# A change to a kernel

A Trainium2 kernel in Tile for eight cores. Each change is traced through the code before it is run; then its result is given, and at the end why.

## The inputs

From the reference program:

~~~python
kernel_name = 'mk_xattn_ffn_d1_seqx_r4_626ebd'
~~~

The reference program's inputs, by name, type and shape, before any split over the cores:

~~~text
x: bfloat16 [2, 512, 512]
ctx_512: bfloat16 [2, 1024, 128]
L0_xattn_Wq: bfloat16 [2048, 512]
L0_xattn_w_kc_q: bfloat16 [16, 128, 384]
L0_xattn_w_kc_kv: bfloat16 [16, 128, 128]
L0_xattn_W_qr: bfloat16 [16, 384, 64]
L0_xattn_W_kr: bfloat16 [16, 128, 64]
L0_xattn_Wo: bfloat16 [512, 2048]
L0_ffn_gate_w: bfloat16 [2048, 512]
L0_ffn_gate_b: bfloat16 [2048]
L0_ffn_val_w: bfloat16 [2048, 512]
L0_ffn_val_b: bfloat16 [2048]
L0_ffn_out_w: bfloat16 [512, 2048]
L0_ffn_out_b: bfloat16 [512]
~~~

## The kernel

This version passes the check below.

~~~python
import ml_dtypes
import numpy as np
import concourse.bass as bass
import concourse.tile as tile
from concourse import mybir
from concourse.libnrt import PhysicalAddress, logical_to_physical_core_id
from concourse.kernels.custom_comms.operand import get_peer_info
BF = mybir.dt.bfloat16
F8 = mybir.dt.float8e4
F32 = mybir.dt.float32
OP = mybir.AluOpType
AF = mybir.ActivationFunctionType
AX = mybir.AxisListType
ET = mybir.EngineType
HS = ("core_b", "hbm")
ALL = ("core_a", "core_b", "hbm")
ZLO = 1e-20
ZHI = 1e30
GE = (ET.PE, ET.DVE, ET.Activation, ET.Pool, ET.SP)
MAGIC = 12582912.0
GROUP = [list(range(8))]
def input_shard_spec():
    return {
        "x": ("core_a", None, None),
        "ctx_512": ("core_a", None, None),
        "L0_xattn_Wq": (HS, None),
        "L0_xattn_w_kc_q": (HS, None, None),
        "L0_xattn_w_kc_kv": (HS, None, None),
        "L0_xattn_W_qr": (HS, None, None),
        "L0_xattn_W_kr": (HS, None, None),
        "L0_xattn_Wo": (None, HS),
        "L0_ffn_gate_w": (ALL, None),
        "L0_ffn_val_w": (ALL, None),
        "L0_ffn_out_w": (None, ALL),
    }
def _q_tables():
    inv = (1.0 / 10000.0 ** (np.arange(0, 384, 2, dtype=np.float32) / np.float32(384))).astype(np.float32)
    f = np.arange(512, dtype=np.float32)[:, None] * inv[None, :]
    sin = np.repeat(np.sin(f), 2, axis=-1).T
    cos = np.repeat(np.cos(f), 2, axis=-1).T
    sp = np.concatenate([sin[192:], -sin[:192]], axis=0)
    t = np.stack([cos.reshape(3, 128, 512), sp.reshape(3, 128, 512)])
    return np.ascontiguousarray(t.transpose(2, 1, 0, 3)).astype(ml_dtypes.bfloat16)
def _kv_tables():
    inv = (1.0 / 10000.0 ** (np.arange(0, 128, 2, dtype=np.float32) / np.float32(128))).astype(np.float32)
    f = np.arange(1024, dtype=np.float32)[:, None] * inv[None, :]
    sin = np.repeat(np.sin(f), 2, axis=-1)
    cos = np.repeat(np.cos(f), 2, axis=-1)
    sg = np.concatenate([-sin[:, :64], sin[:, 64:]], axis=1)
    t = np.stack([cos, sg]).reshape(2, 128, 8, 128)
    return np.ascontiguousarray(t.transpose(1, 0, 2, 3)).astype(ml_dtypes.bfloat16)
def _route(arm, r):
    lg = arm.logical - arm.logical % 8 + r
    pa = PhysicalAddress.from_phys(logical_to_physical_core_id(lg, arm.node_id_4), node_id=arm.node_id_4)
    return get_peer_info(arm.pa, pa)
def _some_engines(mask, n, start):
    bits = [i for i in range(16) if mask >> i & 1]
    return sum(1 << bits[(start + k) % len(bits)] for k in range(n))
def kernel(tc: tile.TileContext, ins: dict, outs: list) -> None:
    nc = tc.nc
    V, A, T, G, SP = nc.vector, nc.scalar, nc.tensor, nc.gpsimd, nc.sync
    out = outs[0]
    qtab_d = nc.inline_tensor(_q_tables(), name="qtab")
    kvtab_d = nc.inline_tensor(_kv_tables(), name="kvtab")
    ident_d = nc.inline_tensor(np.eye(128).astype(ml_dtypes.bfloat16), name="identc")
    with (
        tc.tile_pool(name="w", bufs=1) as W,
        tc.tile_pool(name="work", bufs=2) as K,
        tc.tile_pool(name="ptp", bufs=4) as PTP,
        tc.tile_pool(name="ps_s", bufs=3, space=bass.MemoryType.PSUM) as PS,
        tc.tile_pool(name="ps_a", bufs=1, space=bass.MemoryType.PSUM) as PA,
        tc.tile_pool(name="ps_c", bufs=3, space=bass.MemoryType.PSUM) as PC,
        tc.manual_schedule(engines={ET.PE, ET.DVE, ET.Activation, ET.SP, ET.Pool}),
    ):
        xt = W.tile([128, 4, 512], BF, name="xt", tag="e6")
        xr = ins["x"][0, :, :].rearrange("(t p) d -> p t d", p=128)
        ident = W.tile([128, 128], BF, name="ident")
        wq = W.tile([128, 4, 512], BF, name="wq", tag="e7")
        wqs = ins["L0_xattn_Wq"][:, :].rearrange("(h p) d -> p h d", p=128)
        wqr = W.tile([128, 4, 3, 64], BF, name="wqr")
        wkr = W.tile([128, 4, 64], BF, name="wkr")
        wkcq = W.tile([128, 4, 384], BF, name="wkcq", tag="e9")
        wkcqs = ins["L0_xattn_w_kc_q"][:, :, :].rearrange("h k q -> k h q")
        ctx = W.tile([128, 8, 128], BF, name="ctx")
        kvtab = W.tile([128, 2, 8, 128], BF, name="kvtab_s", tag="e8")
        qtab = W.tile([128, 3, 2, 512], BF, name="qtab_s", tag="e1")
        SP.dma_start(out=xt[:, 0, :], in_=xr[:, 0, :])
        A.dma_start(out=xt[:, 1, :], in_=xr[:, 1, :])
        SP.dma_start(out=wq[:, 0, :], in_=wqs[:, 0, :])
        A.dma_start(out=ident[:], in_=ident_d[:])
        SP.dma_start(out=xt[:, 2, :], in_=xr[:, 2, :])
        A.dma_start(out=xt[:, 3, :], in_=xr[:, 3, :])
        SP.dma_start(out=ctx[:], in_=ins["ctx_512"][0, :, :].rearrange("(p b) d -> p b d", p=128))
        SP.dma_start(out=wqr[:], in_=ins["L0_xattn_W_qr"][:, :, :].rearrange("h (p c) r -> p h c r", c=3))
        SP.dma_start(out=wkr[:], in_=ins["L0_xattn_W_kr"][:, :, :].rearrange("h d r -> d h r"))
        SP.dma_start(out=kvtab[:], in_=kvtab_d[:])
        SP.dma_start(out=wkcq[:, 0, :], in_=wkcqs[:, 0, :])
        for c in range(3):
            SP.dma_start(out=qtab[:, c, :, :], in_=qtab_d[:, c, :, :])
        SP.dma_start(out=wq[:, 1:4, :], in_=wqs[:, 1:4, :])
        SP.dma_start(out=wkcq[:, 1:4, :], in_=wkcqs[:, 1:4, :])
        wgv = W.tile([128, 2, 2, 512], BF, name="wgv", tag="e2")
        for i, n in enumerate(("L0_ffn_gate_w", "L0_ffn_val_w")):
            SP.dma_start(out=wgv[:, i, :, :], in_=ins[n][:, :].rearrange("(j p) d -> p j d", p=128))
        wout = W.tile([128, 4, 256], BF, name="wout")
        SP.dma_start(out=wout[:], in_=ins["L0_ffn_out_w"][:, :].rearrange("(o p) h -> p o h", p=128))
        wkv = W.tile([128, 4, 128], BF, name="wkv")
        SP.dma_start(out=wkv[:], in_=ins["L0_xattn_w_kc_kv"][:, :, :].rearrange("h k d -> k h d"))
        wo = W.tile([128, 4, 512], BF, name="wo")
        SP.dma_start(out=wo[:], in_=ins["L0_xattn_Wo"][:, :].rearrange("(o p) h -> p o h", p=128))
        pid = SP.partition_id()
        grp = SP.snap(pid % 4)
        xown = W.tile([128, 512], BF, name="xown")
        SP.dma_start(out=xown[:], in_=ins["x"][0, bass.ds(grp * 128, 128), :])
        gbr = W.tile([128, 1024], BF, name="gbr")
        vb = W.tile([128, 1024], BF, name="vb")
        vbr = W.tile([128, 1024], BF, name="vbr")
        ob = W.tile([128, 512], BF, name="ob")
        SP.dma_start(out=ob[:], in_=ins["L0_ffn_out_b"][:].unsqueeze(0).partition_broadcast(128))
        SP.dma_start(out=gbr[:], in_=ins["L0_ffn_gate_b"][1024:2048].unsqueeze(0).partition_broadcast(128))
        SP.dma_start(out=vbr[:], in_=ins["L0_ffn_val_b"][1024:2048].unsqueeze(0).partition_broadcast(128))
        SP.dma_start(out=vb[:], in_=ins["L0_ffn_val_b"][0:1024].unsqueeze(0).partition_broadcast(128))
        negh = W.tile([128, 4], F32, name="negh")
        V.memset(negh[:], -0.5)
        onesf = W.tile([128, 128], F32, name="onesf")
        V.memset(onesf[:], 1.0)
        c128 = W.tile([128, 1], F32, name="c128")
        V.memset(c128[:], 128.0 / 127.0)
        wz = W.tile([128, 512], BF, name="wz")
        V.memset(wz[:], 0.0)
        kvr = W.tile([128, 8, 136], BF, name="kvr")
        G.memset(kvr[:, :, 128:129], 1.0)
        dum = W.tile([128, 1], F32, name="dum")
        A.activation(out=dum[:], in_=negh[:, 0:1], func=AF.Exp)
        def psc(dt=F32):
            return PC.tile([128, 512] if dt == F32 else [128, 1024], dt, tag="c", name="psc")
        def warm(n, m=512, pool=None):
            if pool is None:
                wp = PA.tile([128, 512], F32, tag="av", name="wp")
            else:
                wp = PS.tile([128, 512], F32, tag="sc", name="wp")
            for _ in range(n):
                T.matmul(wp[:, 0:m], lhsT=wz[:, 0:128], rhs=wz[:, 0:m], start=True, stop=True)
        def a4(ap, a=4):
            return ap.rearrange("p (a b) -> p a b", a=a)
        def ecopy(eng, dst, srct):
            if eng is A:
                A.copy(out=dst, in_=srct)
            else:
                V.tensor_copy(out=dst, in_=srct)
        wqc = W.tile([128, 4, 512], BF, name="wqc", tag="e5")
        wqT = W.tile([128, 4, 512], BF, name="wqT")
        wqrT = W.tile([128, 2, 448], BF, name="wqrT")
        wkrT = W.tile([128, 2, 128], BF, name="wkrT")
        wfold = W.tile([128, 4, 6, 128], BF, name="wfold")
        woT = W.tile([128, 4, 512], BF, name="woT")
        vo = W.tile([128, 2052], BF, name="vo")
        wom = W.tile([128, 4], F32, name="wom")
        wob = W.tile([128, 4], BF, name="wob")
        starts = [0, 128, 256, 192, 320, 64]
        def wq_tr(h, eng=None):
            pt = psc(BF)
            for d in range(4):
                T.transpose(pt[:, d * 128 : (d + 1) * 128], wqc[:, h, d * 128 : (d + 1) * 128], ident[:])
            if eng is V:
                V.tensor_copy(out=wqT[:, :, h * 128 : (h + 1) * 128], in_=a4(pt[:, 0:512]))
            else:
                A.copy(out=wqT[:, :, h * 128 : (h + 1) * 128], in_=a4(pt[:, 0:512]))
        def rope_tr(p, eng):
            pt = psc(BF)
            for c in range(3):
                for j in range(2):
                    T.transpose(
                        pt[64 * j : 64 * j + 64, c * 128 : (c + 1) * 128], wqr[:, 2 * p + j, c, :], ident[:]
                    )
            T.transpose(
                pt[:, 384:512], wkr[:, 2 * p : 2 * p + 2, :].rearrange("p h r -> p (h r)"), ident[:]
            )
            ecopy(eng, wqrT[:, p, 0:384].rearrange("p (a c) -> p c a", c=3), a4(pt[:, 0:384], 3))
            ecopy(eng, wkrT[:, p, :], pt[:, 384:512])
            V.tensor_copy(out=wqrT[:, p, 384:448], in_=wqrT[:, p, 0:64])
        def fold(h, eng):
            lo = 64 * (h % 2)
            for part in range(2):
                pf = psc()
                for c in range(3):
                    s0 = starts[part * 3 + c]
                    T.matmul(
                        pf[:, c * 128 : (c + 1) * 128],
                        lhsT=wqrT[lo : lo + 64, h // 2, s0 : s0 + 128],
                        rhs=wkrT[lo : lo + 64, h // 2, :], start=True, stop=True,
                    )
                dst = wfold[:, h, part * 3 : part * 3 + 3, :]
                if eng is A:
                    A.copy(out=dst, in_=a4(pf[:, 0:384], 3))
                else:
                    V.tensor_copy(out=dst, in_=a4(pf[:, 0:384], 3))
        def vo_tr(h):
            pt = psc(BF)
            for o in range(4):
                T.transpose(pt[:, o * 128 : (o + 1) * 128], wo[:, o, h * 128 : (h + 1) * 128], ident[:])
            hs = slice(h, h + 1)
            A.activation(out=woT[:, h, :], in_=pt[:, 0:512], func=AF.Identity, accum_out=wom[:, hs])
            V.tensor_scalar(out=wob[:, hs], in0=wom[:, hs], scalar1=1.0 / 512, scalar2=None, op0=OP.mult)
            V.tensor_scalar(out=wom[:, hs], in0=wom[:, hs], scalar1=-1.0 / 512, scalar2=None, op0=OP.mult)
            V.tensor_scalar(out=woT[:, h, :], in0=woT[:, h, :], scalar1=wom[:, hs], scalar2=None, op0=OP.add)
        def vo_mm(h, eng):
            pf = psc()
            T.matmul(pf[:], lhsT=wkv[:, h, :], rhs=woT[:, h, :], start=True, stop=True)
            ecopy(eng, vo[:, h * 512 : (h + 1) * 512], pf[:])
        def vo_mean():
            pf = PS.tile([128, 512], F32, tag="sc", name="pvm")
            for h in range(4):
                T.matmul(pf[:, h : h + 1], lhsT=wkv[:, h, :], rhs=wob[:, h : h + 1], start=True, stop=True)
            V.tensor_copy(out=vo[:, 2048:2052], in_=pf[:, 0:4])
        mvx = W.tile([128, 2], F32, name="mvx")
        ones2 = W.tile([128, 256], BF, name="ones2")
        nmT = W.tile([128, 128], BF, name="nmT")
        nm2 = W.tile([128, 2], BF, name="nm2")
        def x_stat():
            st = K.tile([128, 6], F32, name="st")
            V.bn_stats(out=st[:], in_=xown[:])
            V.bn_aggr(out=mvx[:], in_=st[:])
            V.tensor_scalar(out=nm2[:, 0:1], in0=mvx[:, 0:1], scalar1=-1.0, scalar2=None, op0=OP.mult)
            V.scalar_tensor_tensor(
                out=nm2[:, 1:2], in0=mvx[:, 0:1], scalar=-1.0, in1=nm2[:, 0:1], op0=OP.mult, op1=OP.subtract
            )
        def fall_zero():
            for f in range(2):
                G.memset(fall[f][:], 0.0)
        def x_row():
            pn = psc(BF)
            T.transpose(pn[0:2, 0:128], nm2[:], ident[:])
            V.tensor_copy(out=nmT[0:2, :], in_=pn[0:2, 0:128])
        lnT = W.tile([128, 4, 512], BF, name="lnT", tag="f1")
        qpT = W.tile([128, 4, 512], BF, name="qpT")
        st_q = {}
        def qhk(h):
            pq = psc()
            for d in range(4):
                T.matmul(
                    pq[:], lhsT=wqT[:, d, h * 128 : (h + 1) * 128], rhs=lnT[:, d, :], start=d == 0, stop=d == 3
                )
            qT = K.tile([128, 512], BF, name="qT")
            A.copy(out=qT[:], in_=pq[:])
            st_q["qT"] = qT
            st_q["u"] = K.tile([128, 3, 2, 512], BF, name="u")
        def qbig(h, c):
            pb = psc()
            T.matmul(pb[:], lhsT=wkcq[:, h, c * 128 : (c + 1) * 128], rhs=st_q["qT"][:], start=True, stop=True)
            qb = K.tile([128, 512], BF, name="qb", tag="qT" if c == 2 else "qb")
            A.copy(out=qb[:], in_=pb[:])
            for k in range(2):
                V.tensor_tensor(out=st_q["u"][:, c, k, :], in0=qb[:], in1=qtab[:, c, k, :], op=OP.mult)
        def qrot(h, cs):
            if 0 in cs:
                st_q["pq2"] = psc()
            pq2 = st_q["pq2"]
            for c in cs:
                for k in range(2):
                    T.matmul(
                        pq2[:], lhsT=wfold[:, h, k * 3 + c, :], rhs=st_q["u"][:, c, k, :],
                        start=k + c == 0, stop=k + c == 3,
                    )
            if 2 in cs:
                V.tensor_tensor(out=qpT[:, h, :], in0=pq2[:], in1=rbc[:], op=OP.mult)
        mv = W.tile([128, 4, 2], F32, name="mv")
        ve = W.tile([128, 4], F32, name="ve")
        rstd = W.tile([128, 4], F32, name="rstd")
        rbc = W.tile([128, 512], F32, name="rbc")
        def ln_stats(t):
            st = K.tile([128, 6], F32, name="st")
            V.bn_stats(out=st[:], in_=xt[:, t, :])
            V.bn_aggr(out=mv[:, t, :], in_=st[:])
        def ln_rstd():
            V.tensor_scalar(out=ve[:], in0=mv[:, :, 1], scalar1=1e-5, scalar2=None, op0=OP.add)
            G.tensor_tensor(out=rstd[:], in0=ve[:], in1=negh[:], op=OP.pow)
        rhl = W.tile([128, 2, 4], BF, name="rhl")
        def ln_split():
            V.tensor_copy(out=rhl[:, 0, :], in_=rstd[:])
            V.tensor_tensor(out=rhl[:, 1, :], in0=rstd[:], in1=rhl[:, 0, :], op=OP.subtract)
        def ln_bcast():
            pr = st_q["pr"] = PA.tile([128, 512], F32, tag="av", name="pr")
            for t in range(4):
                for k in range(2):
                    T.matmul(
                        pr[:, t * 128 : (t + 1) * 128], lhsT=rhl[:, k, t : t + 1].broadcast_to([128, 128]),
                        rhs=ident[:], start=k == 0, stop=k == 1,
                    )
        def x_tr(t):
            pt = psc(BF)
            for d in range(4):
                T.transpose(pt[:, d * 128 : (d + 1) * 128], xt[:, t, d * 128 : (d + 1) * 128], ident[:])
            A.copy(out=lnT[:, :, t * 128 : (t + 1) * 128], in_=a4(pt[:, 0:512]))
        pq0 = PS.tile([128, 512], F32, tag="sc", name="pq0")
        def qhk0(t):
            for d in range(4):
                T.matmul(
                    pq0[:, t * 128 : (t + 1) * 128], lhsT=wqT[:, d, 0:128], rhs=lnT[:, d, t * 128 : (t + 1) * 128],
                    start=d == 0, stop=d == 3,
                )
        ln_stats(0)
        ln_stats(1)
        stw = K.tile([128, 6], F32, name="st")
        mvw = W.tile([128, 2], F32, name="mvw")
        V.bn_stats(out=stw[:], in_=wq[:, 0, :])
        V.bn_aggr(out=mvw[:], in_=stw[:])
        V.tensor_scalar(out=wqc[:, 0, :], in0=wq[:, 0, :], scalar1=mvw[:, 0:1], scalar2=None, op0=OP.subtract)
        ln_stats(2)
        ln_stats(3)
        ln_rstd()
        kt = W.tile([128, 8, 128], BF, name="kt")
        kc = W.tile([128, 8, 128], BF, name="kc")
        G.tensor_tensor(out=kt[:, :, 0:64], in0=ctx[:, :, 64:128], in1=kvtab[:, 1, :, 0:64], op=OP.mult)
        fall = [W.tile([128, 8, 256], BF, name="fall%d" % f) for f in range(2)]
        warm(6)
        x_tr(0)
        x_tr(1)
        warm(1)
        x_tr(2)
        wq_tr(0)
        x_tr(3)
        warm(1)
        for t in range(4):
            qhk0(t)
        st_q["qT"] = K.tile([128, 512], BF, name="qT")
        st_q["u"] = K.tile([128, 3, 2, 512], BF, name="u")
        A.copy(out=st_q["qT"][:], in_=pq0[:])
        V.tensor_tensor(out=kt[:, :, 64:128], in0=ctx[:, :, 0:64], in1=kvtab[:, 1, :, 64:128], op=OP.mult)
        V.tensor_tensor(out=kc[:], in0=ctx[:], in1=kvtab[:, 0, :, :], op=OP.mult)
        ln_split()
        rope_tr(0, A)
        warm(1)
        V.tensor_tensor(out=kvr[:, :, 0:128], in0=kc[:], in1=kt[:], op=OP.add)
        kvrT = W.tile([128, 1024], BF, name="kvrT")
        qbig(0, 0)
        qbig(0, 1)
        qbig(0, 2)
        ln_bcast()
        fold(0, A)
        pk = PS.tile([128, 1024], BF, tag="sc", name="pk")
        for b in range(8):
            T.transpose(pk[:, b * 128 : (b + 1) * 128], kvr[:, b, 0:128], ident[:])
        A.copy(out=kvrT[:, 0:512], in_=pk[:, 0:512])
        A.copy(out=rbc[:], in_=st_q["pr"][:])
        mvh = W.tile([128, 4, 2], F32, name="mvh")
        def wq_mean(h):
            st = K.tile([128, 6], F32, name="st")
            V.bn_stats(out=st[:], in_=wq[:, h, :])
            V.bn_aggr(out=mvh[:, h, :], in_=st[:])
        def wq_sub(h, eng):
            eng.tensor_scalar(out=wqc[:, h, :], in0=wq[:, h, :], scalar1=mvh[:, h, 0:1], scalar2=None, op0=OP.subtract)
        def wq_center(h, eng):
            wq_mean(h)
            wq_sub(h, eng)
        wq_mean(1)
        qrot(0, (0, 1))
        qrot(0, (2,))
        wq_sub(1, V)
        A.copy(out=kvrT[:, 512:1024], in_=pk[:, 512:1024])
        rope_tr(1, A)
        wq_center(2, G)
        hlT = W.tile([128, 256], BF, name="hlT")
        G.memset(ones2[:], 1.0)
        G.memset(nmT[:], 0.0)
        G.memset(hlT[:], 0.0)
        wsrc = (wgv[:, 0, :, :], wgv[:, 1, :, :], wout[:, :, :])
        asum = W.tile([128, 3], F32, name="asum")
        hp = W.tile([128, 3], F32, name="hp")
        hn = W.tile([128, 3], F32, name="hn")
        gsc = W.tile([128, 3], F32, name="gsc")
        wgvT = W.tile([128, 2, 4, 256], BF, name="wgvT")
        woutT = W.tile([128, 2, 512], BF, name="woutT")
        wgvA = [W.tile([128, 8, 4, 256], BF, name="wgvA%d" % i) for i in range(2)]
        woutA = W.tile([128, 8, 2, 512], BF, name="woutA")
        def gam_sum(i, eng):
            if eng is A:
                junk = K.tile([128, 1024], BF, name="junk", tag="ka")
                A.activation(
                    out=junk[:], in_=wsrc[i].rearrange("p a b -> p (a b)"), func=AF.Abs,
                    accum_out=asum[:, i : i + 1],
                )
                return
            V.tensor_reduce(
                out=asum[:, i : i + 1], in_=wsrc[i].rearrange("p a b -> p (a b)"), axis=AX.X, op=OP.add,
                apply_absolute_value=True,
            )
        gall = W.tile([16, 8, 3], F32, name="gall")
        def gam_send():
            pg = psc()
            T.matmul(pg[0:16, 0:3], lhsT=onesf[:, 0:16], rhs=asum[:], start=True, stop=True)
            gs = W.tile([16, 3], F32, name="gs")
            V.tensor_copy(out=gs[:], in_=pg[0:16, 0:3])
            with tc.collective(replica_groups=GROUP, shared_outs=[gall[:]], sems=1) as cc:
                inc = cc.remote_dma_broadcast_einops(
                    gall[:], gs[:], remote_sem=cc.sems[0], repeat="R p f -> S p R f"
                )
                cc.wait_inc(cc.sems[0], inc, acquire=[gall[:]])
        def gam_get():
            pg2 = psc()
            T.matmul(
                pg2[:, 0:24], lhsT=onesf[0:16, :], rhs=gall[:].rearrange("p a b -> p (a b)"), start=True, stop=True
            )
            gam = W.tile([128, 3], F32, name="gam")
            V.tensor_reduce(out=gam[:], in_=pg2[:, 0:24].rearrange("p (r f) -> p f r", f=3), axis=AX.X, op=OP.add)
            V.tensor_scalar(
                out=gam[:], in0=gam[:], scalar1=1.0 / (16 * 2048 * 512), scalar2=1e-5, op0=OP.mult, op1=OP.max
            )
            V.tensor_scalar(out=hp[:], in0=gam[:], scalar1=0.5, scalar2=None, op0=OP.mult)
            V.tensor_scalar(out=hn[:], in0=gam[:], scalar1=-0.5, scalar2=None, op0=OP.mult)
            V.tensor_scalar(out=gsc[:], in0=gam[:], scalar1=1.0 / 127.0, scalar2=None, op0=OP.mult)
        st_w = {}
        def tern_q(i):
            sf = wsrc[i].rearrange("p a b -> p (a b)")
            lo = K.tile([128, 1024], BF, name="tlo", tag="ka")
            hi = K.tile([128, 1024], BF, name="thi", tag="kc")
            qw = K.tile([128, 1024], BF, name="qw", tag="kb")
            V.tensor_scalar(out=lo[:], in0=sf, scalar1=hn[:, i : i + 1], scalar2=None, op0=OP.is_lt)
            V.tensor_scalar(out=hi[:], in0=sf, scalar1=hp[:, i : i + 1], scalar2=None, op0=OP.is_gt)
            V.tensor_tensor(out=qw[:], in0=hi[:], in1=lo[:], op=OP.subtract)
            st_w[i] = qw
        def tern_t(i, eng):
            qw = st_w[i]
            pt = psc(BF) if i < 2 else PA.tile([128, 1024], BF, tag="av", name="pt2")
            if i < 2:
                for d in range(4):
                    for j in range(2):
                        T.transpose(
                            pt[:, d * 256 + j * 128 : d * 256 + (j + 1) * 128],
                            qw[:, j * 512 + d * 128 : j * 512 + (d + 1) * 128], ident[:],
                        )
                ecopy(eng, wgvT[:, i, :, :].rearrange("p a b -> p (a b)"), pt[:])
            else:
                for j in range(2):
                    for o in range(4):
                        T.transpose(
                            pt[:, j * 512 + o * 128 : j * 512 + (o + 1) * 128],
                            qw[:, o * 256 + j * 128 : o * 256 + (j + 1) * 128], ident[:],
                        )
                st_w["pt2"] = pt
        def tern_e2(j):
            A.copy(out=woutT[:, j, :], in_=st_w["pt2"][:, 512 * j : 512 * j + 512])
        ctxA = W.tile([128, 4, 3, 128], BF, name="ctxA")
        ctxB = W.tile([128, 512], BF, name="ctxB")
        zA = W.tile([128, 3, 4], F32, name="zA")
        st_a = {}
        def S(h, lb):
            sc = PS.tile([128, 512], F32, tag="sc", name="sc")
            T.matmul(sc[:], lhsT=kvrT[:, lb * 128 : (lb + 1) * 128], rhs=qpT[:, h, :], start=True, stop=True)
            pe = PTP.tile([128, 512], BF, name="pe")
            A.activation(out=pe[:], in_=sc[:], func=AF.Exp)
            st_a[lb] = pe
        def AV(h, lb):
            if lb == 0:
                st_a["av"] = PA.tile([128, 4, 256], F32, tag="av", name="av")
            av = st_a["av"]
            for sb in range(4):
                T.matmul(
                    av[:, sb, 0:129], lhsT=st_a[lb][:, sb * 128 : (sb + 1) * 128], rhs=kvr[:, lb, 0:129],
                    start=lb == 0 and sb % 2 == 0, stop=lb == 7 and sb % 2 == 1,
                )
        def norm(h):
            av = st_a["av"]
            rz = K.tile([128, 4], F32, name="rz")
            V.reciprocal(out=rz[:], in_=av[:, :, 128])
            if h == 3:
                guard(av[:, :, 128], 4, "b")
            cn = K.tile([128, 4, 128], BF, name="cn")
            for f in range(2) if h == 3 else [slice(0, 4)]:
                fs = slice(2 * f, 2 * f + 2) if h == 3 else f
                n = 2 if h == 3 else 4
                V.tensor_tensor(
                    out=cn[:, fs, :], in0=av[:, fs, 0:128],
                    in1=rz[:, fs].unsqueeze(2).broadcast_to([128, n, 128]), op=OP.mult,
                )
            if h < 3:
                V.tensor_copy(out=zA[:, h, :], in_=av[:, :, 128])
            st_a["cn"] = cn
        def cn_tr(h):
            pt = psc(BF)
            for sb in range(4):
                T.transpose(pt[:, sb * 128 : (sb + 1) * 128], st_a["cn"][:, sb, :], ident[:])
            V.tensor_copy(out=ctxA[:, :, h, :], in_=a4(pt[:, 0:512]))
        def run(fs):
            for f in fs:
                f[0](*f[1:])
        rcA = W.tile([128, 4, 3, 128], BF, name="rcA")
        rcB = W.tile([128, 4, 128], BF, name="rcB")
        voA = []
        st_c = {}
        w0v = wgvA[0][:].rearrange("p r b c -> p r (b c)")
        w1v = wgvA[1][:].rearrange("p r b c -> p r (b c)")
        wov = woutA[:].rearrange("p r a b -> p r (a b)")
        def open_group():
            voA.extend(W.tile([128, 2052], BF, name="voA%d" % g, tag=t) for g, t in enumerate(("e6", "e7", "e5", "e8")))
            st_c["cm"] = tc.collective(
                replica_groups=GROUP, shared_outs=[rcA[:], rcB[:], w0v, w1v, wov] + [v[:] for v in voA], sems=10, stream="p"
            )
            st_c["cc"] = st_c["cm"].__enter__()
        def group_send(i, srcf, dstf, local=False):
            cc = st_c["cc"]
            for arm in tc.SwitchCoreId([ET.Pool], n=128):
                r = arm.logical % 8
                base = r - r % 4
                trs = []
                for j in range(4):
                    if local and j == r % 4:
                        continue
                    pi = _route(arm, base + j)
                    n = 5 if local else 4
                    trs.append(
                        bass.RemoteDMATransfer(
                            dma_engine_mask=_some_engines(pi.peer_dma_mask, n, n * ((j - r - 1) % 4)),
                            srcs=[srcf(j)],
                            dsts=[bass.Dst(dstf(r % 4), rid=pi.peer_routing_id, pnc=pi.peer_pid,
                                           write_sem=cc.sems[i].sem)],
                        )
                    )
                cc.remote_dma_fused(trs, local_sem=cc.sems[6 + i])
                if local:
                    G.tensor_copy(out=dstf(r % 4), in_=srcf(r % 4))
        def wcast(i, dst, srct):
            cc = st_c["cc"]
            cc.remote_dma_broadcast_einops(
                dst, srct, remote_sem=cc.sems[3 + i], repeat="R p f -> S p R f",
                local_sem=cc.sems[9] if i == 0 else None,
            )
        def w_send(i):
            wcast(i, (w0v, w1v)[i], wgvT[:, i, :, :].rearrange("p b c -> p (b c)"))
        def vo_send():
            open_group()
            group_send(
                0, lambda j: vo[:], lambda g: voA[g][:], True
            )
        zst = {}
        def guard(z, n, tag):
            c1 = W.tile([128, n], F32, name="zc1" + tag)
            c2 = W.tile([128, n], F32, name="zc2" + tag)
            zcn = W.tile([128, 1], F32, name="zcn" + tag)
            V.tensor_scalar(out=c1[:], in0=z, scalar1=ZLO, scalar2=None, op0=OP.is_ge)
            V.scalar_tensor_tensor(
                out=c2[:], in0=z, scalar=ZHI, in1=c1[:], op0=OP.is_le, op1=OP.mult, accum_out=zcn[:]
            )
            zst[tag] = zcn
        def flag(tag, eng):
            pz = PS.tile([128, 512], F32, tag="sc", name="pz") if tag == "b" else psc()
            T.matmul(pz[0:1, 0:1], lhsT=zst[tag][:], rhs=onesf[:, 0:1], start=True, stop=True)
            zi = W.tile([1, 1], mybir.dt.int32, name="zi" + tag)
            ecopy(eng, zi[:], pz[0:1, 0:1])
            zst[tag] = zi
        def fallback(off, qs, dst, bank):
            bb = bank[:].bitcast(BF)
            m2 = K.tile([128, 2], F32, name="m2")
            nm = K.tile([128, 1], F32, name="nm")
            for f in range(2):
                T.matmul(bank[:], lhsT=qs, rhs=kvrT[:, 512 * f : 512 * f + 512], start=True, stop=True)
                V.tensor_reduce(out=m2[:, f : f + 1], in_=bank[:], axis=AX.X, op=OP.max)
            V.tensor_reduce(out=nm[:], in_=m2[:], axis=AX.X, op=OP.max)
            V.tensor_scalar(out=nm[:], in0=nm[:], scalar1=-1.0, scalar2=None, op0=OP.mult)
            pf = K.tile([128, 1024], BF, name="pf", tag="u")
            for f in range(2):
                T.matmul(bank[:], lhsT=qs, rhs=kvrT[:, 512 * f : 512 * f + 512], start=True, stop=True)
                A.activation(out=pf[:, 512 * f : 512 * f + 512], in_=bank[:], func=AF.Exp, bias=nm[:])
            for lb in range(8):
                T.transpose(bb[:, lb * 128 : (lb + 1) * 128], pf[:, lb * 128 : (lb + 1) * 128], ident[:])
            pfT = K.tile([128, 1024], BF, name="pfT", tag="u")
            V.tensor_copy(out=pfT[:], in_=bb)
            for lb in range(8):
                T.matmul(
                    bank[:, 0:129], lhsT=pfT[:, lb * 128 : (lb + 1) * 128], rhs=kvr[:, lb, 0:129],
                    start=lb == 0, stop=lb == 7,
                )
            rzf = K.tile([128, 1], F32, name="rzf")
            V.reciprocal(out=rzf[:], in_=bank[:, 128:129])
            cnf = K.tile([128, 128], BF, name="cnf")
            V.tensor_scalar(out=cnf[:], in0=bank[:, 0:128], scalar1=rzf[:], scalar2=None, op0=OP.mult)
            T.transpose(bb[:, 0:128], cnf[:], ident[:])
            V.tensor_copy(out=dst, in_=bb[:, 0:128])
        def redo(tag, full, hs):
            good = nc.values_load(zst[tag][0:1, 0:1], engines=GE, min_val=0, max_val=full)
            with tc.If(good < full):
                bank = PS.tile([128, 512], F32, tag="sc", name="fb") if tag == "b" else PC.tile([128, 512], F32, tag="c", name="fb")
                with tc.For_i(0, 4, 1) as it:
                    off = it * 128
                    for h in hs:
                        if h == 3:
                            dst = ctxB[:, bass.ds(off, 128)]
                        else:
                            dst = ctxA[:].rearrange("p a b c -> p (a b c)")[:, bass.ds(it * 384 + h * 128, 128)]
                        fallback(off, qpT[:, h, bass.ds(off, 128)], dst, bank)
        def guard_a():
            guard(zA[:].rearrange("p a b -> p (a b)"), 12, "a")
        def send_a():
            redo("a", 1536, (0, 1, 2))
            group_send(
                1, lambda j: ctxA[:, j, :, :].rearrange("p a b -> p (a b)"),
                lambda g: rcA[:, g, :, :].rearrange("p a b -> p (a b)"),
            )
        xs = []
        def xs_init():
            xs.extend((psc(), psc()))
            for f in range(2):
                T.matmul(xs[f][:, 0:256], lhsT=ident[:], rhs=xown[:, 256 * f : 256 * f + 256], start=True, stop=False)
                T.matmul(xs[f][:, 0:256], lhsT=nmT[:], rhs=ones2[:, 0:256], start=False, stop=False)
        fills = {
            0: {2: [(wq_tr, 1, V), (gam_sum, 0, V), (gam_sum, 1, V)],
                3: [(fold, 1, V)], 8: [(gam_sum, 2, A), (wq_center, 3, G)], 9: [(wq_tr, 2), (gam_send,), (vo_tr, 0), (fall_zero,)]},
            1: {2: [(fold, 2, V)], 3: [(vo_mm, 0, V), (vo_tr, 1)], 4: [(vo_tr, 2)], 5: [(vo_mm, 1, A), (x_stat,)],
                6: [(vo_tr, 3)], 7: [(vo_mm, 2, V), (wq_tr, 3)],
                8: [(x_row,), (vo_mm, 3, V), (vo_mean,), (vo_send,)], 9: [(gam_get,)]},
            2: {2: [(fold, 3, V), (tern_q, 0)], 5: [(tern_t, 0, V), (w_send, 0)]},
            3: {2: [(guard_a,)], 3: [(xs_init,), (flag, "a", V)], 4: [(send_a,), (tern_q, 1)], 6: [(tern_q, 2)], 8: [(tern_t, 1, A)] },
        }
        for h in range(4):
            def fill(k):
                run(fills[h].get(k, []))
            more = h < 3
            for lb in range(3):
                S(h, lb)
            if 0 < h < 3:
                qhk(h + 1)
            if h == 3:
                cn_tr(2)
            fill(2)
            AV(h, 0)
            S(h, 3)
            if h == 0:
                qhk(1)
            fill(3)
            if 0 < h < 3:
                qbig(h + 1, 0)
            AV(h, 1)
            S(h, 4)
            fill(4)
            if more:
                qbig(h + 1, min(h, 1))
            AV(h, 2)
            S(h, 5)
            if 0 < h < 3:
                cn_tr(h - 1)
            fill(5)
            if more:
                qbig(h + 1, 1 + min(h, 1))
            AV(h, 3)
            S(h, 6)
            fill(6)
            if h == 0:
                qbig(1, 2)
            elif more:
                qrot(h + 1, (0,))
            AV(h, 4)
            S(h, 7)
            fill(7)
            if more:
                qrot(h + 1, ((0, 1), (1,), (1, 2))[h])
            AV(h, 5)
            if h < 2:
                qrot(h + 1, (2,))
            fill(8)
            AV(h, 6)
            fill(9)
            AV(h, 7)
            norm(h)
        gbb = W.tile([128, 1024], BF, name="gbb", tag="e9")
        SP.dma_start(out=gbb[:], in_=ins["L0_ffn_gate_b"][0:1024].unsqueeze(0).partition_broadcast(128))
        def xs_mm(g, h, fs=(0, 1)):
            for f in fs:
                T.matmul(
                    xs[f][:, 0:256], lhsT=rcA[:, g, h, :] if h < 3 else rcB[:, g, :],
                    rhs=voA[g][:, h * 512 + 256 * f : h * 512 + 256 * f + 256],
                    start=False, stop=g == 3 and h == 3,
                )
        def xm_mm(g, h):
            T.matmul(
                pmn[:, 0:1], lhsT=rcA[:, g, h, :] if h < 3 else rcB[:, g, :],
                rhs=voA[g][:, 2048 + h : 2049 + h], start=g + h == 0, stop=g == 3 and h == 3,
            )
        cc = st_c["cc"]
        cc.wait_inc(cc.sems[0], 15, acquire=[v[:] for v in voA])
        cc.wait_inc(cc.sems[1], 16, acquire=[rcA[:]])
        order = [(g, h) for g in range(4) for h in range(3)]
        def xs_next(n):
            for _ in range(n):
                xs_mm(*order.pop(0))
        def ctx_tr(f):
            pt = PS.tile([128, 1024], BF, tag="sc", name="pt3")
            for k in range(2):
                T.transpose(pt[:, k * 128 : (k + 1) * 128], st_a["cn"][:, 2 * f + k, :], ident[:])
            ecopy(A, ctxB[:, 256 * f : 256 * f + 256], pt[:, 0:256])
        xs_next(3)
        flag("b", A)
        ctx_tr(0)
        xs_next(1)
        ctx_tr(1)
        redo("b", 512, (3,))
        group_send(2, lambda j: ctxB[:, j * 128 : (j + 1) * 128], lambda g: rcB[:, g, :])
        w_send(1)
        xs_next(8)
        cc.wait_inc(cc.sems[2], 16, acquire=[rcB[:]])
        for f in range(2):
            for g in range(4):
                xs_mm(g, 3, (f,))
        A.activation(out=dum[:], in_=negh[:, 0:1], func=AF.Silu)
        ve2 = W.tile([128, 1], F32, name="ve2")
        rs2 = W.tile([128, 1], F32, name="rs2")
        sqj = K.tile([128, 512], BF, name="sqj", tag="qb")
        v2h = W.tile([128, 2], F32, name="v2h")
        mxh = W.tile([128, 2], F32, name="mxh")
        for f in range(2):
            V.tensor_reduce(
                out=mxh[:, f : f + 1], in_=xs[f][:, 0:256], axis=AX.X, op=OP.max, apply_absolute_value=True
            )
            A.activation(
                out=sqj[:, 256 * f : 256 * f + 256], in_=xs[f][:, 0:256], func=AF.Square, scale=512.0**-0.5,
                accum_out=v2h[:, f : f + 1],
            )
        mx = W.tile([128, 1], F32, name="mx")
        V.tensor_scalar(
            out=mx[:], in0=mxh[:, 0:1], scalar1=mxh[:, 1:2], scalar2=1e-5 * 1e-5**0.5, op0=OP.max, op1=OP.max
        )
        imx = W.tile([128, 1], F32, name="imx")
        V.reciprocal(out=imx[:], in_=mx[:])
        mt = W.tile([128, 1], F32, name="mt")
        tern_t(2, None)
        pmn = PS.tile([128, 512], F32, tag="sc", name="pmn")
        for g in range(4):
            for h in range(4):
                xm_mm(g, h)
        warm(5, pool=PS)
        xq = W.tile([128, 512], BF, name="xq")
        xq1 = W.tile([128, 512], F32, name="xq1", tag="e4")
        xqT = W.tile([128, 4, 128], BF, name="xqT")
        xb = W.tile([128, 512], F32, name="xb", tag="e8")
        sls = [slice(0, 256), slice(256, 512)]
        A.activation(
            out=xq1[:, sls[1]], in_=xs[1][:, 0:256], func=AF.Relu, scale=imx[:], bias=c128[:]
        )
        xps = [slice(0, 128), slice(128, 256)]
        V.tensor_scalar(
            out=xq1[:, sls[0]], in0=xs[0][:, 0:256], scalar1=imx[:], scalar2=127.0, op0=OP.mult, op1=OP.mult
        )
        for sl in xps:
            V.tensor_scalar(
                out=xq1[:, sl], in0=xq1[:, sl], scalar1=127.0, scalar2=MAGIC, op0=OP.min, op1=OP.add
            )
        for sl in xps:
            V.tensor_scalar(
                out=xq[:, sl], in0=xq1[:, sl], scalar1=MAGIC - 128.0, scalar2=MAGIC, op0=OP.max, op1=OP.subtract
            )
        V.tensor_scalar(
            out=xq1[:, sls[1]], in0=xq1[:, sls[1]], scalar1=127.0, scalar2=255.0, op0=OP.mult, op1=OP.min
        )
        for d in range(2):
            ptd = psc(BF) if d == 0 else PS.tile([128, 1024], BF, tag="sc", name="ptd")
            T.transpose(ptd[:, 0:128], xq[:, d * 128 : (d + 1) * 128], ident[:])
            ecopy((V, A)[d], xqT[:, d, :], ptd[:, 0:128])
        V.scalar_tensor_tensor(
            out=ve2[:], in0=v2h[:, 0:1], scalar=1e-5, in1=v2h[:, 1:2], op0=OP.add, op1=OP.add
        )
        G.tensor_tensor(out=rs2[:], in0=ve2[:], in1=negh[:, 0:1], op=OP.pow)
        V.tensor_scalar(
            out=xq[:, sls[1]], in0=xq1[:, sls[1]], scalar1=MAGIC, scalar2=MAGIC + 128.0, op0=OP.add, op1=OP.subtract
        )
        V.tensor_tensor(out=mt[:], in0=pmn[:, 0:1], in1=mvx[:, 0:1], op=OP.add)
        chunks = ((0, 512), (512, 512), (1024, 512), (1536, 256), (1792, 256))
        def wsl(c, i, d):
            c0, w = chunks[c]
            if w == 512:
                return wgvA[i][:, 2 * c : 2 * c + 2, d, :]
            return wgvA[i][:, c0 // 256, d, :]
        gas, vas = {}, {}
        def gate_mm(c, ds=(0, 1, 2, 3)):
            c0, w = chunks[c]
            if 0 in ds:
                gas[c] = PS.tile([128, 512], F32, tag="sc", name="ga")
            for d in ds:
                T.matmul(
                    gas[c][:, 0:w], lhsT=xqT[:, d, :], rhs=wsl(c, 0, d), start=d == 0, stop=d == 3 and c < 2
                )
            if c >= 2:
                T.matmul(gas[c][:, 0:w], lhsT=hlT[:, 0:128], rhs=gbr[:, c0 - 1024 : c0 - 1024 + w], start=False, stop=True)
        cc.wait_inc(cc.sems[3], 16, acquire=[w0v])
        gate_mm(0, (0,))
        gate_mm(1, (0,))
        ptx = PS.tile([128, 1024], BF, tag="sc", name="ptx")
        for d in range(2):
            T.transpose(ptx[:, d * 128 : (d + 1) * 128], xq[:, 256 + d * 128 : 256 + (d + 1) * 128], ident[:])
        V.tensor_copy(out=xqT[:, 2:4, :].rearrange("p a b -> p (a b)"), in_=ptx[:, 0:256])
        gate_mm(0, (1,))
        gate_mm(1, (1,))
        tern_e2(0)
        tern_e2(1)
        wcast(2, wov, woutT[:].rearrange("p a b -> p (a b)"))
        gx = W.tile([128, 1], F32, name="gx")
        V.tensor_scalar(out=gx[:], in0=mx[:], scalar1=rs2[:], scalar2=1e-5, op0=OP.mult, op1=OP.max)
        sgv = W.tile([128, 2], F32, name="sgv")
        V.tensor_scalar(out=sgv[:], in0=gsc[:, 0:2], scalar1=gx[:], scalar2=None, op0=OP.mult)
        hm = W.tile([128, 4], F32, name="hm")
        V.memset(hm[:, 3:4], 1e-5)
        hf = W.tile([128, 2049], F32, name="hh", tag="e1")
        x3 = W.tile([128, 512], F32, name="x3", tag="e4")
        for f in range(2):
            A.activation(out=x3[:, sls[f]], in_=xs[f][:, 0:256], func=AF.Identity, bias=mt[:])
        G.tensor_tensor(out=xb[:], in0=x3[:], in1=ob[:], op=OP.add)
        cc.wait_inc(cc.sems[6], 15, acquire_for_writing=[vo[:]], block_collective=True)
        cc.wait_inc(cc.sems[7], 16, acquire_for_writing=[ctxA[:]], block_collective=True)
        cc.wait_inc(cc.sems[8], 16, acquire_for_writing=[ctxB[:]], block_collective=True)
        cc.wait_inc(
            cc.sems[9], nc.gpsimd.remote_dma_broadcast_local_sem_inc,
            acquire_for_writing=[wgvT[:, 0, :, :].rearrange("p b c -> p (b c)")], block_collective=True,
        )
        cc.wait_inc(cc.sems[4], 16, acquire=[w1v])
        cc.wait_inc(cc.sems[5], 16, acquire=[wov])
        st_c["cm"].__exit__(None, None, None)
        def hmax(c, w=None):
            c0 = chunks[c][0]
            w = w or chunks[c][1]
            V.tensor_reduce(
                out=hm[:, c : c + 1], in_=hf[:, c0 : c0 + w], axis=AX.X, op=OP.max, apply_absolute_value=True
            )
        def bias_row():
            ph = psc(BF)
            for i in range(2):
                T.transpose(ph[0:2, 128 * i : 128 * i + 128], hl[:, i, :], ident[:])
            A.copy(out=hlT[0:2, :], in_=ph[0:2, 0:256])
        def val_mm(c):
            c0, w = chunks[c]
            vas[c] = psc()
            for d in range(4):
                T.matmul(vas[c][:, 0:w], lhsT=xqT[:, d, :], rhs=wsl(c, 1, d), start=d == 0, stop=d == 3 and c < 2)
            if c >= 2:
                T.matmul(
                    vas[c][:, 0:w], lhsT=hlT[:, 128:256], rhs=vbr[:, c0 - 1024 : c0 - 1024 + w], start=False, stop=True
                )
        g2s, v1s = {}, {}
        def gate_ev(c):
            c0, w = chunks[c]
            cs = slice(c0, c0 + w)
            g2s[c] = K.tile([128, 512], F32, name="g2", tag="kb")
            if c < 2:
                g1 = K.tile([128, 512], F32, name="g1", tag="ka")
                V.scalar_tensor_tensor(
                    out=g1[:], in0=gas[c][:], scalar=sgv[:, 0:1], in1=gbb[:, cs], op0=OP.mult, op1=OP.add
                )
                A.activation(out=g2s[c][:], in_=g1[:], func=AF.Silu)
            else:
                A.activation(out=g2s[c][:, 0:w], in_=gas[c][:, 0:w], func=AF.Silu, scale=sgv[:, 0:1])
        def val_ev(c):
            c0, w = chunks[c]
            cs = slice(c0, c0 + w)
            v1s[c] = K.tile([128, 512], F32, name="v1", tag="kc")
            V.scalar_tensor_tensor(
                out=v1s[c][:, 0:w], in0=vas[c][:, 0:w], scalar=sgv[:, 1:2], in1=vb[:, cs], op0=OP.mult, op1=OP.add
            )
        def hprod(c):
            c0, w = chunks[c]
            if c < 2:
                V.tensor_tensor(out=hf[:, c0 : c0 + w], in0=g2s[c][:, 0:w], in1=v1s[c][:, 0:w], op=OP.mult)
            else:
                V.scalar_tensor_tensor(
                    out=hf[:, c0 : c0 + w], in0=vas[c][:, 0:w], scalar=sgv[:, 1:2], in1=g2s[c][:, 0:w],
                    op0=OP.mult, op1=OP.mult,
                )
        gate_mm(0, (2, 3))
        gate_mm(1, (2, 3))
        gate_ev(0)
        gate_ev(1)
        isg = W.tile([128, 2], F32, name="isg")
        V.reciprocal(out=isg[:], in_=sgv[:])
        hl = W.tile([128, 2, 2], BF, name="hl")
        V.tensor_copy(out=hl[:, :, 0], in_=isg[:])
        V.tensor_tensor(out=hl[:, :, 1], in0=isg[:], in1=hl[:, :, 0], op=OP.subtract)
        val_mm(0)
        val_mm(1)
        val_ev(0)
        bias_row()
        hprod(0)
        gate_mm(2)
        val_ev(1)
        hprod(1)
        gate_ev(2)
        hmax(0)
        val_mm(2)
        hmax(1)
        gate_mm(3)
        gate_ev(3)
        val_mm(3)
        hprod(2)
        gate_mm(4)
        gate_ev(4)
        hprod(3)
        val_mm(4)
        hmax(2)
        V.tensor_reduce(out=hf[:, 2048:2049], in_=hm[:, 0:4], axis=AX.X, op=OP.max)
        hprod(4)
        mh = W.tile([128, 1], F32, name="mh")
        V.tensor_reduce(out=mh[:], in_=hf[:, 1536:2049], axis=AX.X, op=OP.max, apply_absolute_value=True)
        imh = W.tile([128, 1], F32, name="imh")
        V.reciprocal(out=imh[:], in_=mh[:])
        warm(9)
        hqT = W.tile([128, 16, 128], BF, name="hqT", tag="f1")
        po = [PA.tile([128, 512], F32, tag="av", name="po2a"), PS.tile([128, 512], F32, tag="sc", name="po2b")]
        q1 = [K.tile([128, 512], F32, name="q1", tag=("ka", "kb", "kb", "kc")[c]) for c in range(4)]
        hq = [K.tile([128, 512], BF, name="hq", tag=("qT", "qT", "qb", "qb")[c]) for c in range(4)]
        pieces = ((0, 128), (128, 128), (256, 256), (512, 256), (768, 256), (1024, 256), (1280, 256), (1536, 512))
        def q_at(i, tiles):
            c0, w = pieces[i]
            return tiles[c0 // 512][:, c0 % 512 : c0 % 512 + w]
        def q_h(i):
            c0, w = pieces[i]
            return hf[:, c0 : c0 + w]
        def q_r(i):
            A.activation(out=q_at(i, q1), in_=q_h(i), func=AF.Relu, scale=imh[:], bias=c128[:])
        def q_d(i, step, eng=V):
            if step == 0:
                eng.tensor_scalar(out=q_at(i, q1), in0=q_h(i), scalar1=imh[:], scalar2=127.0, op0=OP.mult, op1=OP.mult)
            elif step == 1:
                eng.tensor_scalar(
                    out=q_at(i, q1), in0=q_at(i, q1), scalar1=127.0, scalar2=MAGIC, op0=OP.min, op1=OP.add
                )
            else:
                eng.tensor_scalar(
                    out=q_at(i, hq), in0=q_at(i, q1), scalar1=MAGIC - 128.0, scalar2=MAGIC, op0=OP.max, op1=OP.subtract
                )
        def q_v1(i):
            V.tensor_scalar(out=q_at(i, q1), in0=q_at(i, q1), scalar1=127.0, scalar2=255.0, op0=OP.mult, op1=OP.min)
        def q_v2(i):
            V.tensor_scalar(
                out=q_at(i, hq), in0=q_at(i, q1), scalar1=MAGIC, scalar2=MAGIC + 128.0, op0=OP.add, op1=OP.subtract
            )
        pts = {}
        def q_t(i):
            src = q_at(i, hq)
            if i == 7:
                pts[i] = [psc(BF), psc(BF)]
                for j in range(4):
                    T.transpose(pts[i][j // 2][:, (j % 2) * 128 : (j % 2 + 1) * 128], src[:, j * 128 : (j + 1) * 128], ident[:])
                return
            pts[i] = psc(BF)
            for j in range(pieces[i][1] // 128):
                T.transpose(pts[i][:, j * 128 : (j + 1) * 128], src[:, j * 128 : (j + 1) * 128], ident[:])
        def q_e(i, eng):
            c0, w = pieces[i]
            if eng is None:
                for f, e in ((0, A), (1, V)):
                    k0 = c0 // 128 + 2 * f
                    ecopy(e, hqT[:, k0 : k0 + 2, :].rearrange("p a b -> p (a b)"), pts[i][f][:, 0:256])
                return
            ecopy(
                eng, hqT[:, c0 // 128 : (c0 + w) // 128, :].rearrange("p a b -> p (a b)"), pts[i][:, 0:w]
            )
        def q_mm(f, *ks):
            for k in ks:
                T.matmul(
                    po[f][:, 0:256], lhsT=hqT[:, k, :], rhs=woutA[:, k // 2, k % 2, 256 * f : 256 * f + 256],
                    start=k == 0, stop=k == 15,
                )
        q_d(7, 0, G)
        q_d(7, 1, G)
        for i in (2, 3, 4, 5):
            q_r(i)
        for step in range(3):
            q_d(0, step)
            q_d(1, step)
        q_t(0)
        q_t(1)
        q_v1(2)
        q_e(0, V)
        q_v2(2)
        q_e(1, V)
        q_mm(0, 0)
        q_t(2)
        q_mm(1, 0)
        q_e(2, A)
        q_r(6)
        q_v1(3)
        q_v1(4)
        q_v2(3)
        q_v2(4)
        q_mm(0, 1)
        q_mm(1, 1)
        q_t(3)
        q_v1(5)
        q_e(3, V)
        q_v2(5)
        q_v1(6)
        q_mm(0, 2, 3)
        q_mm(1, 2)
        q_t(4)
        q_e(4, A)
        q_mm(1, 3)
        q_mm(0, 4, 5)
        q_t(5)
        q_v2(6)
        q_d(7, 2)
        q_e(5, A)
        q_mm(0, 6, 7)
        q_t(6)
        q_e(6, A)
        q_mm(1, 4)
        q_t(7)
        q_e(7, None)
        q_mm(0, 8, 9, 10, 11, 12, 13, 14, 15)
        q_mm(1, 5, 6, 7, 8, 9, 10, 11, 12, 13, 14, 15)
        so = W.tile([128, 1], F32, name="so")
        V.tensor_scalar(out=so[:], in0=mh[:], scalar1=gsc[:, 2:3], scalar2=None, op0=OP.mult)
        fin = W.tile([128, 2, 256], BF, name="fin")
        oview = out[:, :, :].rearrange("b (g p) d -> p (b g) d", p=128)
        for f in range(2):
            V.scalar_tensor_tensor(
                out=fin[:, f, :], in0=po[f][:, 0:256], scalar=so[:], in1=xb[:, 256 * f : 256 * f + 256],
                op0=OP.mult, op1=OP.add,
            )
        with tc.collective(
            replica_groups=GROUP, shared_outs=[fall[0][:], fall[1][:]], sems=2, stream="f"
        ) as cc:
            for arm in tc.SwitchCoreId([ET.Pool], n=128):
                r = arm.logical % 8
                pi = _route(arm, 0)
                for f in range(2):
                    cc.remote_dma(
                        fall[f][:, r, :], fin[:, f, :], remote_sem=cc.sems[f], pid=pi.peer_pid,
                        routing_id=pi.peer_routing_id,
                        dma_engine_mask=_some_engines(pi.peer_dma_mask, 8, 0),
                    )
                if r == 0:
                    for f in range(2):
                        cc.wait_inc(cc.sems[f], 64, acquire=[fall[f][:]])
        for f in range(2):
            (SP if f == 0 else A).dma_start(out=oview[:, :, 256 * f : 256 * f + 256], in_=fall[f][:])
~~~

## The check

Each version is built for the chip and then run in the instruction-level simulator with its race detector on. The run must end, and the outputs must be finite and agree with the reference within bounds. A version can fail by a data race, a semaphore race, a deadlock, NaN or inf, wrong values, a read of memory that it has not written, or a refusal by the build. The simulator fills memory that was never written with NaN and refuses most reads of bytes that still belong to an earlier tile. Tile gives a tile its slot at its first write; tiles of one tag take their slots in the order in which the code first writes them, while other ready work may be reordered; a deadlock over slots is found when the kernel is built.

## Change 1, to the kernel above

~~~diff
--- before.py
+++ after.py
@@ -795,8 +795,8 @@
         V.tensor_scalar(out=gx[:], in0=mx[:], scalar1=rs2[:], scalar2=1e-5, op0=OP.mult, op1=OP.max)
         sgv = W.tile([128, 2], F32, name="sgv")
         V.tensor_scalar(out=sgv[:], in0=gsc[:, 0:2], scalar1=gx[:], scalar2=None, op0=OP.mult)
-        hm = W.tile([128, 4], F32, name="hm")
-        V.memset(hm[:, 3:4], 1e-5)
+        hm = W.tile([128, 5], F32, name="hm")
+        V.memset(hm[:, 4:5], 1e-5)
         hf = W.tile([128, 2049], F32, name="hh", tag="e1")
         x3 = W.tile([128, 512], F32, name="x3", tag="e4")
         for f in range(2):
@@ -891,10 +891,11 @@
         hprod(3)
         val_mm(4)
         hmax(2)
-        V.tensor_reduce(out=hf[:, 2048:2049], in_=hm[:, 0:4], axis=AX.X, op=OP.max)
+        hmax(3)
         hprod(4)
+        V.tensor_reduce(out=hf[:, 2048:2049], in_=hm[:], axis=AX.X, op=OP.max)
         mh = W.tile([128, 1], F32, name="mh")
-        V.tensor_reduce(out=mh[:], in_=hf[:, 1536:2049], axis=AX.X, op=OP.max, apply_absolute_value=True)
+        V.tensor_reduce(out=mh[:], in_=hf[:, 1792:2049], axis=AX.X, op=OP.max, apply_absolute_value=True)
         imh = W.tile([128, 1], F32, name="imh")
         V.reciprocal(out=imh[:], in_=mh[:])
         warm(9)
~~~

### Trace

1. Hunks in order.
 - Hunk 1: `hm` grows from `[128, 4]` to `[128, 5]` F32, and the memset of 1e-5 moves from column 3 to column 4. It touches pool `W`, the default tag from the name `hm`, 4 more bytes per partition before padding.
 - Hunk 2: the reduce of `hm[:, 0:4]` into `hf[:, 2048:2049]` is removed. `hmax(3)` is added after `hmax(2)`. After `hprod(4)` a reduce of `hm[:]` into `hf[:, 2048:2049]` is added. The `mh` reduce shrinks from `hf[:, 1536:2049]` to `hf[:, 1792:2049]`.

2. Coverage of the maximum. `chunks = ((0, 512), (512, 512), (1024, 512), (1536, 256), (1792, 256))`. `hmax(c)` reads `hf[:, c0 : c0 + w]` and writes `hm[:, c : c + 1]`.
 - `hmax(0)`: columns 0 to 511 into column 0.
 - `hmax(1)`: 512 to 1023 into column 1.
 - `hmax(2)`: 1024 to 1535 into column 2.
 - `hmax(3)`: c0 = 1536, w = 256, so 1536 to 1791 into column 3.
 - Memset: column 4 holds 1e-5.
 The `mh` reduce reads 1792 to 2048, that is 256 products of chunk 4 and the combined cell at 2048, 257 elements. Every column of 0 to 2047 enters exactly once, and the floor enters through column 4. Before the change the set was 0 to 1535 plus floor in the cell, then 1536 to 2047 read directly. The maximum is the same number, since max does not round.

3. Is every column of `hm` written before `in_=hm[:]` reads it? Columns 0, 1 and 2 come from `hmax(0)`, `hmax(1)`, `hmax(2)` in the lines above. Column 3 comes from the new `hmax(3)`, and column 4 from `V.memset(hm[:, 4:5], 1e-5)`. `hm[:]` has exactly five columns, so nothing unwritten is read.

4. Is `hf[:, 1536:1792]` written before `hmax(3)` reads it? The order of the text is `hprod(2)`, `gate_mm(4)`, `gate_ev(4)`, `hprod(3)`, `val_mm(4)`, `hmax(2)`, `hmax(3)`. `hprod(3)` writes `hf[:, 1536 : 1792]` by `scalar_tensor_tensor` on V, ahead of the read. The Trainium skill's VectorE page warns that the drain alone does not make a same-engine read after a write safe; the semaphores here are generated from tile access history, and nothing in the changed lines sits in a `tile_critical`. The same covers `hmax(3)` followed by the `hm` reduce, with `hprod(4)` between, and the `hm` reduce directly followed by the `mh` reduce that reads 2048. That last adjacent pair is the new tight one: a `[P,1]` result consumed at the tail of the next stream. It is a tracked overlap of `hf`, so a wait is emitted.

5. Does moving the cell write past `hprod(4)` disturb another reader of 2048? `hf` has 2049 columns and `q_h` reads at most 1536 + 512 = 2048 exclusive. Only the `mh` reduce reads 2048. `hprod(4)` writes 1792 to 2047, disjoint from 2048.

6. Can the schedule deadlock? V runs `hprod(3)`, `hmax(2)`, `hmax(3)`, `hprod(4)`. `hprod(4)` needs `vas[4]` from `val_mm(4)` and `g2s[4]` from `gate_ev(4)`.
 - `g2s` uses tag "kb" with two slots: chunk 4's tile takes chunk 2's slot, released after `hprod(2)`, which stands earlier on V.
 - `val_mm(4)` takes a "c" slot of three; none of its release conditions needs `hmax(3)`.
 `hmax(3)` depends only on `hprod(3)`. No cycle is added.

7. Is the new V work legal? `hmax(3)` is a one-input SBUF F32 reduce with `apply_absolute_value=True`, the form already used by the other calls of `hmax`. The `hm` reduce takes 5 elements to 1 with `OP.max` and no absolute value; all five are nonnegative, as four are absolute maxima and one is 1e-5. The combined cell is positive, and the outer absolute value leaves it alone. All outputs start at 4-byte multiples: offset 2048 × 4 = 8192 bytes. No PSUM operand is involved in these three.

8. Space. `hm` goes from 16 to 20 bytes per partition; growth is small and fits inside one padded unit. `hf` keeps tag "e1" and its shape.

9. Later consumers. `imh = 1/mh`, `so = mh * gsc`, and `q_r`, `q_d` read `imh`. `mh` has the same value as before. The Pool pieces `q_d(7, 0, G)` read `hf[:, 1536:2048]` after `imh`, hence after `hprod(4)`; `hmax(3)` only reads those columns, so no new write conflicts with them. `hmax(w=None)` resolves `w` to 256 for c = 3.

10. Weighing. No place follows through to a fault. The riskiest new access is the `mh` reduce reading `hf[:, 2048:2049]` straight after V writes it; it is closed by the tracked dependency on `hf` and by the text order of the `hm` reduce before the `mh` reduce. The forecast is a pass with unchanged values.

Verdict before the run: it passes the check (chance of passing: 96 in 100).

### Result

The version passed the check.

## Why change 1 passed

A near version read memory that it had not written, or went out of bounds:

~~~text
concourse.bass_interp.WorkerFailure: Worker process crashed during simulation: 1 (exit code 1), 2 (exit code 1), 3 (exit code 1), 4 (exit code 1), 5 (exit code 1), 6 (exit code 1), 7 (exit code 1), 8 (exit code 1)
Worker 1 raised RuntimeError: Attempt to read data for sbuf tensor hm_1850 (id: 205) accessed memory that's partially uninitialized
(The other workers' errors are in this exception's `raised`, and on stderr.)
~~~

From that version to this one:

~~~diff
--- before.py
+++ after.py
@@ -892,4 +892,5 @@
         val_mm(4)
         hmax(2)
+        hmax(3)
         hprod(4)
         V.tensor_reduce(out=hf[:, 2048:2049], in_=hm[:], axis=AX.X, op=OP.max)
~~~

The change cuts the final reduce from `hf[:, 1536:2049]` to `hf[:, 1792:2049]`, so chunk 3 (columns 1536 to 1791) reaches the maximum only through column 3 of the widened `hm`. The added `hmax(3)` does this: it reads `hf[:, 1536:1792]` after `hprod(3)` wrote it and writes `hm[:, 3:4]`. With `hmax(0)`, `hmax(1)`, `hmax(2)` and `V.memset(hm[:, 4:5], 1e-5)`, all five columns have a writer before `in_=hm[:]` reads them. The last reduce then takes 256 products of chunk 4 and the cell at 2048, 257 elements. Each of the 2048 products and the floor enter the maximum once, so `mh` keeps its value.

The near version differs only by lacking `hmax(3)`. Column 3 is then written by nothing, and the reduce over `hm[:]` reads it: the message names `hm_1850` as "partially uninitialized". In the starting kernel `hm` had four columns, the memset filled column 3, and chunk 3 was read directly from `hf`.

The deciding rule comes from the code and the check together: every byte a `tensor_reduce` reads must have been written. On a chip the near version would use whatever that column held and also omit chunk 3 from the maximum; not run.

The trace in hindsight. The forecast was right. Step 3 decided it by naming a writer for each of the five columns, column 3 among them through "the new `hmax(3)`"; step 2 showed that chunk 3 also depends on that call for its place in the maximum. The counts hold on recount: 1536 to 1791 for chunk 3, 257 elements in the last reduce, 8192 bytes to column 2048. The pass settles for the simulator the doubt of step 4 about the `hm` reduce feeding the `mh` reduce, and for the build the doubt of step 6 about slots. No step rested on left-out lines.

To carry over. When a scratch tile of partial maxima gains a column and the final reduce drops a range, check that every column has a write before the whole-tile read and that one of these writes covers the dropped range.
